# A change to a kernel

A Trainium2 kernel in Tile for eight cores. Each change is traced through the code before it is run; then its result is given, and at the end why.

## The inputs

From the reference program:

~~~python
kernel_name = 'mk_decoder_postln_d1_seqx_r4_c0ace6'
~~~

The reference program's inputs, by name, type and shape, before any split over the cores:

~~~text
x: bfloat16 [4, 512, 256]
ctx_512: bfloat16 [4, 1024, 128]
L0_attn_Wq: bfloat16 [256, 1024]
L0_attn_Wk: bfloat16 [256, 1024]
L0_attn_Wv: bfloat16 [256, 1024]
L0_attn_Wo: bfloat16 [1024, 256]
L0_attn_bo: bfloat16 [256]
L0_xattn_Wk: bfloat16 [256, 256]
L0_xattn_bk: bfloat16 [256]
L0_xattn_Wq: bfloat16 [256, 256]
L0_xattn_bq: bfloat16 [256]
L0_xattn_Wv: bfloat16 [256, 256]
L0_xattn_bv: bfloat16 [256]
L0_xattn_Wck: bfloat16 [128, 256]
L0_xattn_bck: bfloat16 [256]
L0_xattn_Wcq: bfloat16 [256, 256]
L0_xattn_bcq: bfloat16 [256]
L0_xattn_Wcv: bfloat16 [128, 256]
L0_xattn_bcv: bfloat16 [256]
L0_xattn_Wp: bfloat16 [256, 256]
L0_xattn_bp: bfloat16 [256]
L0_ffn_w1: bfloat16 [1024, 256]
L0_ffn_conv_w: bfloat16 [1024, 1, 3]
L0_ffn_conv_b: bfloat16 [1024]
L0_ffn_w2: bfloat16 [256, 1024]
~~~

## The kernel

This version passes the check below. Parts that the changes do not touch are left out, as marked.

~~~python
import ml_dtypes
import numpy as np
import concourse.bass as bass
import concourse.tile as tile
from concourse import mybir
from concourse.libnrt import (
    PhysicalAddress,
    get_dma_mask_from_physical,
    logical_to_physical_core_id,
)
BF = mybir.dt.bfloat16
F16 = mybir.dt.float16
F32 = mybir.dt.float32
ALU = mybir.AluOpType
ACTF = mybir.ActivationFunctionType
# ... lines 16 to 27 left out
def _peer(arm, dst_rank):
# ... lines 29 to 31 left out
    mask = get_dma_mask_from_physical(arm.pa.phys, phys)
    return pa.pnc, pa.rid, mask
def _constants():
    ident = np.eye(128, dtype=np.float32)
    e0 = np.zeros((128, 128), np.float32)
    e0[0, :] = 1.0
# ... lines 38 to 40 left out
    masks = np.zeros((2, 128, 2, 64), np.float32)
    i = np.arange(64)[:, None]
    c = np.arange(64)[None, :]
    for p in range(2):
        masks[p, :64, 0] = i <= c
# ... lines 46 to 52 stand in the diff
    nc = tc.nc
    out = outs[0]
    G = [list(range(8))]
    consts_np, masks_np = _constants()
    ctab = nc.inline_tensor(consts_np, name="ctab")
# ... lines 58 to 65 left out
    ):
# ... lines 67 to 69 left out
        xv = ins["x"][:, :, :].rearrange("b (a kb i two) d -> b two a i kb d", two=2, i=64, a=2)
# ... lines 71 to 77 left out
        def wload(eng, pid, name, key):
            w = t_([128, 2, 512], BF, name)
            eng.dma_start(
                out=w[:],
                in_=ins[key][:, :].rearrange("(k p) n -> p k n", p=128)[:, :, bass.ds((pid % 2) * 512, 512)],
# ... lines 83 to 85 left out
        wk = wload(nc.scalar, pid_ac, "wk", "L0_attn_Wk")
        wq = wload(nc.scalar, pid_ac, "wq", "L0_attn_Wq")
        load_xk(1)
        wv = wload(nc.sync, pid_sp, "wv", "L0_attn_Wv")
        msk = t_([128, 2, 64], BF, "msk")
        nc.gpsimd.dma_start(
            out=msk[:].rearrange("p a b -> p (a b)"), in_=mtab[bass.ds(pid_pl % 2, 1)].squeeze(0)
# ... lines 93 to 114 left out
        for i, nm in enumerate(["bcq", "bq", "bck", "bk", "bv", "bcv"]):
            nc.gpsimd.dma_start(out=bias[:, i, :], in_=ins[f"L0_xattn_{nm}"][:].rearrange("(g p) -> p g", p=128))
# ... lines 117 to 122 left out
        def wload2(eng, name, key):
            w = t_([128, 2, 256], BF, name)
            eng.dma_start(out=w[:], in_=ins[key][:, :].rearrange("(k p) n -> p k n", p=128))
            return w
        wcq = wload2(nc.sync, "wcq", "L0_xattn_Wcq")
        wq2 = wload2(nc.sync, "wq2", "L0_xattn_Wq")
# ... lines 129 to 165 left out
        V2 = [t_([128, 2, 16, 17], BF, f"V2{k}") for k in range(2)]
        for k in range(2):
            nc.gpsimd.memset(V2[k][:, :, :, 16:17], 1.0)
        ones32 = t_([128, 128], F32, "ones32")
        nc.gpsimd.memset(ones32[:], 1.0)
        cbp = t_([128, 1024], BF, "cbp")
        nc.gpsimd.memset(cbp[:], 0.0)
        nc.gpsimd.dma_start(out=cbp[0:1, :], in_=ins["L0_ffn_conv_b"][None, :])
        ident = cst[:, 0:128]
        e0 = cst[:, 128:256]
        hm = cst[:, 256:264]
        hmB = t_([128, 8, 128], BF, "hmB")
        nc.gpsimd.tensor_copy(out=hmB[:], in_=hm.rearrange("p (h o) -> p h o", o=1).to_broadcast([128, 8, 128]))
        ident16 = t_([128, 128], F16, "ident16")
        nc.gpsimd.tensor_copy(out=ident16[:], in_=ident)
        cnt = {"F": 0, "D": 0}
        def nextP(kind):
            cnt[kind] += 1
            bufs = PF if kind == "F" else PD
            return bufs[cnt[kind] % len(bufs)]
# ... lines 186 to 192 left out
        ):
# ... lines 194 to 198 left out
            def send(parts_fn):
                for arm in tc.SwitchCoreId([POOL], n=NARM):
                    r = arm.logical % 8
                    pnc, rid, mask = _peer(arm, r ^ 1)
                    for o, i, sem in parts_fn(r):
                        cc.remote_dma(o, i, remote_sem=sem, pid=pnc, routing_id=rid, dma_engine_mask=mask)
            def psS(name="S"):
                return ps.tile([128, 2, 512], F32, name=name, tag="S")
            def psO(shape, name="O"):
                return ps.tile(shape, F32, name=name, tag="O", bufs=2)
            def psT(shape, dt, name="T"):
                return ps.tile(shape, dt, name=name, tag="T", bufs=2)
            def vcopy(o, i):
                nc.vector.tensor_copy(out=o, in_=i)
            def scopy(o, i):
                nc.scalar.copy(out=o, in_=i)
            def warm(n):
                st = psT([128, 512], F32, "warm")
# ... lines 217 to 238 stand in the diff
                    P = nextP("F")
                    nc.scalar.activation(
                        out=P[:].rearrange("p a b -> p (a b)"),
                        in_=st[:].rearrange("p a b -> p (a b)"),
                        func=ACTF.Exp,
                        scale=scale,
                    )
                else:
                    P = nextP("D")
                    nc.scalar.activation(
                        out=P[:, :, 64:128],
                        in_=st[:].rearrange("p a (h c) -> p (a h) c", h=8),
                        func=ACTF.Exp,
# ... lines 252 to 264 stand in the diff
            xT = [t_([128, 2, 256], BF, f"xT{a}") for a in range(2)]
            def make_xT(a):
                tp = psT([128, 2, 256], BF)
                for k in range(2):
                    for kt in range(2):
                        nc.tensor.transpose(
                            tp[:, kt, k * 128 : k * 128 + 128], xk[a][:, k, kt * 128 : kt * 128 + 128], ident
                        )
                vcopy(xT[a][:], tp[:])
            def proj_bank(a, w, dst, bank, ce, st):
                for j in range(2):
                    hp = 2 * bank + j
                    for kt in range(2):
                        nc.tensor.matmul(
                            st[:, j], w[:, kt, hp * 128 : hp * 128 + 128], xT[a][:, kt], start=kt == 0, stop=kt == 1
                        )
                ce(dst[:, 2 * bank : 2 * bank + 2], st[:])
            def qflat(a):
                return QT[a][:].rearrange("p h k s i -> p h (k s i)")
            def projv(kb, ce):
                a, k = kb // 2, kb % 2
                st = psT([128, 512], F32, "projv")
                for kt in range(2):
                    nc.tensor.matmul(
                        st[:], xT[a][:, kt, k * 128 : k * 128 + 128], wv[:, kt], start=kt == 0, stop=kt == 1
# ... lines 290 to 309 stand in the diff
                        for h in range(2):
                            nc.tensor.matmul(
                                st[:, h, hp * 128 : hp * 128 + 128],
# ... lines 313 to 322 stand in the diff
                    for hp in range(4):
                        for h in range(2):
                            nc.tensor.matmul(
                                st[:, h].rearrange("p (s x c) -> p s x c", s=2, x=4)[:, :, hp, :],
# ... lines 327 to 335 stand in the diff
                if first:
                    Oc[key] = [psO([128, 4, 65]) for _ in range(2)]
                O = Oc[key]
                for j in range(8):
                    seg = (j % 2) * 4 + j // 2 if s is None else (j % 2) * 8 + s * 4 + j // 2
                    nc.tensor.matmul(
                        O[j // 4][:, j % 4, :],
                        P[:, seg, :],
                        V[kb][:, j, :],
                        start=first and j % 4 == 0,
                        stop=last and j % 4 == 3,
                    )
            def l1_norm(key):
                s, t = key
                O = Oc[key]
                On = work.tile([128, 8, 64], BF, name="On")
                for q in range(2):
# ... lines 353 to 355 left out
                    nc.vector.tensor_tensor(
                        out=On[:, 4 * q : 4 * q + 4],
                        in0=O[q][:, :, 0:64],
                        in1=r.to_broadcast([128, 4, 64]),
                        op=ALU.mult,
# ... lines 361 to 366 left out
            qzc = [[t_([128, 8, 128], BF, f"qzc{t}{g}") for g in range(2)] for t in range(2)]
            qzs = [[t_([128, 8, 128], BF, f"qzs{t}{g}") for g in range(2)] for t in range(2)]
            zz = [t_([128, 256], F32, f"zz{t}") for t in range(2)]
            st1 = {}
            def ln_stats(z, name):
# ... lines 372 to 376 left out
                nc.vector.tensor_scalar(out=rs[:], in0=mv[:, 1:2], scalar1=1e-5, scalar2=None, op0=ALU.add)
                nc.gpsimd.tensor_tensor(out=rs[:], in0=rs[:], in1=mhalf[:, 0:1], op=ALU.pow)
                return mv, rs
            def ln_apply(o, z, mv, rs):
                nc.vector.tensor_scalar(
                    out=o, in0=z, scalar1=mv[:, 0:1], scalar2=rs[:], op0=ALU.subtract, op1=ALU.mult
                )
            def transpose2(src):
                tp = psT([128, 2, 128], BF)
                for kt in range(2):
                    nc.tensor.transpose(tp[:, kt], src[:, kt * 128 : kt * 128 + 128], ident)
                return tp
            def g_qproj(wt, bi, t, qz):
                st = psT([128, 2, 128], F32, "q")
                qs = work.tile([128, 2, 128], BF, name="qs")
                for g in range(2):
                    for kt in range(2):
                        nc.tensor.matmul(
                            st[:, g], wt[:, kt, g * 128 : g * 128 + 128], x1To[t][:, kt], start=kt == 0, stop=kt == 1
                        )
                for g in range(2):
                    nc.vector.tensor_scalar(
                        out=qs[:, g], in0=st[:, g], scalar1=bias[:, bi, g : g + 1], scalar2=None, op0=ALU.add
                    )
                for g in range(2):
                    for q in range(2):
                        nc.vector.tensor_tensor(
                            out=qz[g][:, 4 * q : 4 * q + 4],
                            in0=qs[:, g : g + 1].to_broadcast([128, 4, 128]),
                            in1=hmB[:, 4 * q : 4 * q + 4],
                            op=ALU.mult,
                        )
# ... lines 409 to 414 stand in the diff
                OT = work.tile([128, 4, 128], BF, name="OT")
                vcopy(OT[:], tp[:])
                yield
                acc = psT([128, 256], F32, "acc")
                for hp in range(4):
                    nc.tensor.matmul(acc[:], OT[:, hp], wo[:, hp], start=hp == 0, stop=hp == 3)
                if s == 1:
                    snd = work.tile([128, 256], BF, name="snd")
                    vcopy(snd[:], acc[:])
                    send(lambda r: [(rcv1[t][:], snd[:], s_rcv1[t])])
                    cc.wait_inc(s_rcv1[t], 16, acquire=[rcv1[t][:]])
                    nc.gpsimd.tensor_tensor(out=xbr[:, t], in0=xb[:, t], in1=rcv1[t][:], op=ALU.add)
                    return
# ... lines 428 to 433 stand in the diff
                vcopy(x1To[t][:], tp[:])
                send(lambda r: [(x1Tp[t][:], x1To[t][:], s_x1[t])])
                cc.wait_inc(s_x1[t], 16, acquire=[x1Tp[t][:]])
                yield
# ... lines 438 to 443 stand in the diff
            def ctx_half(i, ce=vcopy):
                tp = psT([128, 512], BF)
                for k in range(4):
                    nc.tensor.transpose(tp[:, k * 128 : k * 128 + 128], ctx_sb[:, 4 * i + k], ident)
                ce(ctxT[i][:], tp[:])
            def ctx_k(g, i, act=False):
                st = psT([128, 512], F32, "kc")
                nc.tensor.matmul(st[:], wck[:, g * 128 : g * 128 + 128], ctxT[i][:], start=True, stop=True)
                if act:
                    nc.scalar.activation(out=KcT[g][i][:], in_=st[:], func=ACTF.Identity, bias=bias[:, 2, g : g + 1])
                else:
                    nc.vector.tensor_scalar(
                        out=KcT[g][i][:], in0=st[:], scalar1=bias[:, 2, g : g + 1], scalar2=None, op0=ALU.add
                    )
            def ctx_v(k2, ce=vcopy):
                st = psT([128, 2, 256], F32, "vc")
                for i in range(2):
                    kb = 2 * k2 + i
                    nc.tensor.matmul(
                        st[:, i], ctxT[kb // 4][:, (kb % 4) * 128 : (kb % 4) * 128 + 128], wcv[:], start=True, stop=True
                    )
                ce(Vc[k2][:, :, :, 0:16], st[:].rearrange("p a (h d) -> p a h d", h=16))
            def g_ctx(i):
                ctx_half(i)
                yield
                ctx_k(0, i)
                yield
                ctx_k(1, i)
                yield
                ctx_v(2 * i)
                yield
                ctx_v(2 * i + 1)
                yield
            def g_one(*fs):
                for f in fs:
                    f()
                    yield
            bpv = t_([128, 256], F32, "bpv")
            def g_bpv():
                bvs = t_([128, 2], BF, "bvs")
                nc.gpsimd.tensor_tensor(out=bvs[:], in0=bias[:, 4], in1=bias[:, 5], op=ALU.add)
                bvb = t_([128, 2, 128], BF, "bvb")
                nc.gpsimd.tensor_copy(
                    out=bvb[:], in_=bvs[:].rearrange("p (g o) -> p g o", o=1).to_broadcast([128, 2, 128])
                )
                yield
                st = psT([128, 256], F32, "bpv")
                for kt in range(2):
                    nc.tensor.matmul(st[:], bvb[:, kt], wp[:, kt], start=kt == 0, stop=kt == 1)
                nc.vector.tensor_tensor(out=bpv[:], in0=st[:], in1=bpb[:], op=ALU.add)
# ... lines 494 to 507 stand in the diff
            def pb(w, dst, bank, ce):
# ... lines 509 to 559 stand in the diff
                c0 = base + 16 * t
                r = Rall[:, c0 : c0 + 16].rearrange("p (h o) -> p h o", o=1)
                nc.vector.reciprocal(out=r, in_=O[:, :, 16:17])
                rb = r.to_broadcast([128, 16, 16])
                if first:
                    nc.vector.tensor_tensor(out=y[t][:], in0=O[:, :, 0:16], in1=rb, op=ALU.mult)
                else:
# ... lines 567 to 580 stand in the diff
                    Oc[key] = psO([128, 16, 17])
                O = Oc[key]
                for j in range(n):
                    nc.tensor.matmul(
                        O[:, h0 + j, :], P[:, j, :], vmat[:, h0 + j, :], start=first and j == 0, stop=last and j == n - 1
                    )
            def cross_step(t, kb, g, n_bg):
                def f(P):
                    l2_pv(P, ("c", t), Vc[kb // 2][:, kb % 2], 8 * g, 8, kb == 0 and g == 0, kb == 7 and g == 1)
# ... lines 590 to 596 stand in the diff
                    n_bg,
                )
            x1k = [t_([128, 2, 2, 2, 64], BF, f"x1k{t}") for t in range(2)]
            K2T = [[t_([128, 256], BF, f"K2T{g}{t}") for t in range(2)] for g in range(2)]
            def g_kv2(t):
                for kt in range(2):
                    nc.gpsimd.tensor_copy(
                        out=x1k[t][:, kt, :, 0, :], in_=x1To[t][:, kt].rearrange("p (k i) -> p k i", i=64)
                    )
                    nc.gpsimd.tensor_copy(
                        out=x1k[t][:, kt, :, 1, :], in_=x1Tp[t][:, kt].rearrange("p (k i) -> p k i", i=64)
                    )
                yield
                xf = x1k[t][:].rearrange("p t k s i -> p t (k s i)")
                st = psT([128, 2, 256], F32, "k2")
                for g in range(2):
                    for kt in range(2):
                        nc.tensor.matmul(
                            st[:, g], wk2[:, kt, g * 128 : g * 128 + 128], xf[:, kt], start=kt == 0, stop=kt == 1
                        )
                for g in range(2):
                    nc.vector.tensor_scalar(
                        out=K2T[g][t][:], in0=st[:, g], scalar1=bias[:, 3, g : g + 1], scalar2=None, op0=ALU.add
                    )
                yield
                st = psT([128, 2, 256], F32, "v2")
                for i in range(2):
                    for kt in range(2):
                        nc.tensor.matmul(
                            st[:, i], xf[:, kt, i * 128 : i * 128 + 128], wv2[:, kt], start=kt == 0, stop=kt == 1
# ... lines 627 to 659 stand in the diff
            wsrcs = [w1b[:], w2b[:].rearrange("p a b -> p (a b)")]
            wqi = [t_([128, 256], BF, f"wqi{i}") for i in range(2)]
            wtap = t_([128, 3, 256], BF, "wtap")
            wmine = t_([128, 1024], BF, "wmine")
            def g_wsum():
                for i in range(2):
                    nc.vector.tensor_reduce(
                        out=wsum[:, i : i + 1], in_=wsrcs[i], axis=AX.X, op=ALU.add, apply_absolute_value=True
                    )
                inc = cc.remote_dma_broadcast_einops(wsr[:], wsum[:], remote_sem=s_ws, repeat="R p f -> S p R f")
                cc.wait_inc(s_ws, inc, acquire=[wsr[:]])
                yield
            def g_ffn_weights():
                tot = psT([128, 16], F32, "tot")
                nc.tensor.matmul(tot[:], ones32[:], wsr[:].rearrange("p r f -> p (r f)"), start=True, stop=True)
                ws2 = t_([128, 2], F32, "ws2")
                nc.vector.tensor_reduce(
                    out=ws2[:], in_=tot[:].rearrange("p (r f) -> p f r", f=2), axis=AX.X, op=ALU.add
                )
                yield
                nc.vector.tensor_scalar(
                    out=wmean[:], in0=ws2[:], scalar1=1.0 / 262144, scalar2=1e-5, op0=ALU.mult, op1=ALU.max
                )
                yield
                nc.vector.tensor_scalar(out=thr[:, 0], in0=wmean[:], scalar1=0.5, scalar2=None, op0=ALU.mult)
                nc.vector.tensor_scalar(out=thr[:, 1], in0=wmean[:], scalar1=-0.5, scalar2=None, op0=ALU.mult)
                yield
                negs = []
                for i in range(2):
# ... lines 689 to 692 left out
                    negs.append(neg)
                yield
# ... lines 695 to 703 left out
                yield
                for j in range(3):
                    nc.vector.tensor_scalar(
                        out=wtap[:, j], in0=wqi[0][:], scalar1=cwb[:, j : j + 1], scalar2=None, op0=ALU.mult
                    )
                yield
                tp = psT([128, 8, 128], BF)
                for kt in range(2):
                    for j in range(3):
                        nc.tensor.transpose(tp[:, kt * 3 + j], wtap[:, j, kt * 128 : kt * 128 + 128], ident)
                for dt_ in range(2):
                    nc.tensor.transpose(tp[:, 6 + dt_], wqi[1][:, dt_ * 128 : dt_ * 128 + 128], ident)
                vcopy(wmine[:], tp[:].rearrange("p a b -> p (a b)"))
                inc = cc.remote_dma_broadcast_einops(wall[:], wmine[:], remote_sem=s_wall, repeat="R p f -> S p R f")
                cc.wait_inc(s_wall, inc, acquire=[wall[:]])
                yield
            x2 = [t_([128, 256], F32, f"x2{t}") for t in range(2)]
            xqT = [t_([128, 128, 2], BF, f"xqT{t}") for t in range(2)]
            def g_l2_out(t):
                tp = transpose2(yb[t][:].rearrange("p h d -> p (h d)"))
                yT = work.tile([128, 2, 128], BF, name="yT")
                vcopy(yT[:], tp[:])
                yield
                acc = psT([128, 256], F32, "accp")
                for kt in range(2):
                    nc.tensor.matmul(acc[:], yT[:, kt], wp[:, kt], start=kt == 0, stop=kt == 1)
                z = work.tile([128, 256], F32, name="z2")
                nc.vector.tensor_tensor(out=z[:], in0=acc[:], in1=x1p[t][:], op=ALU.add)
                mv, rs = ln_stats(z[:], "2")
                zc = work.tile([128, 256], F32, name="zc")
                nc.vector.tensor_scalar(out=zc[:], in0=z[:], scalar1=mv[:, 0:1], scalar2=None, op0=ALU.subtract)
                am = work.tile([128, 5], F32, name="am")
                nc.vector.tensor_reduce(
# ... lines 737 to 742 stand in the diff
                nc.vector.reciprocal(out=am[:, 2:3], in_=am[:, 1:2])
                nc.vector.tensor_scalar(
                    out=am[:, 3:4], in0=am[:, 2:3], scalar1=rs[:], scalar2=127.0, op0=ALU.mult, op1=ALU.mult
                )
                nc.vector.tensor_scalar(
# ... lines 748 to 751 left out
                    op0=ALU.mult,
                    op1=ALU.mult,
# ... lines 754 to 756 left out
                nc.vector.tensor_scalar(
                    out=xr[:], in0=zc[:], scalar1=am[:, 3:4], scalar2=MAGIC, op0=ALU.mult, op1=ALU.add
                )
                nc.vector.tensor_scalar(
                    out=xq[:], in0=xr[:], scalar1=MAGIC, scalar2=am[:, 4:5], op0=ALU.subtract, op1=ALU.mult
                )
                yield
                tp = transpose2(xq)
                vcopy(xqT[t][:], tp[:].rearrange("p k c -> p c k"))
                def wparts(r):
                    o = (1 if r % 2 else 0) + 128 * t
                    return [(W[:, o : o + 128, :], xqT[t][:], s_w[t])]
                send(wparts)
# ... lines 770 to 826 stand in the diff
            for hh in range(2):
                ffn_mm(0, hh, 2)
            for hh in range(2):
                ffn_mm(1, hh, 0)
                ffn_mm(1, hh, 2)
            h2, hx = {}, {}
            def ffn_act(t):
                hm2 = work.tile([128, 2], F32, name="hm2")
# ... lines 835 to 846 stand in the diff
                    )
                hm_ = work.tile([128, 4], F32, name="hmx")
                nc.vector.tensor_tensor(out=hm_[:, 0:1], in0=hm2[:, 0:1], in1=hm2[:, 1:2], op=ALU.max)
                nc.vector.tensor_scalar(
                    out=hm_[:, 1:2], in0=hm_[:, 0:1], scalar1=2e-5, scalar2=1.0 / 127, op0=ALU.max, op1=ALU.mult
                )
                nc.vector.reciprocal(out=hm_[:, 2:3], in_=hm_[:, 1:2])
                nc.vector.tensor_scalar(
                    out=hm_[:, 3:4],
                    in0=hm_[:, 1:2],
                    scalar1=wmean[:, 1:2],
                    scalar2=0.5,
                    op0=ALU.mult,
                    op1=ALU.mult,
                )
# ... lines 862 to 868 stand in the diff
                    nc.vector.tensor_scalar(
                        out=hr[:], in0=h2[t, hh][:], scalar1=hx[t][:, 2:3], scalar2=MAGIC, op0=ALU.mult, op1=ALU.add
                    )
                    hrs.append(hr)
                for hh in range(2):
                    tp = psT([128, 4, 128], F16, "ht")
                    for ho in range(4):
                        nc.tensor.transpose(tp[:, ho], hrs[hh][:, ho * 128 : ho * 128 + 128], ident16[:])
                    hq = work.tile([128, 4, 128], BF, name=f"hq{hh}")
# ... lines 878 to 884 stand in the diff
                            stop=hh == 1 and ho == 3,
                        )
# ... lines 887 to 893 stand in the diff
                ln_apply(ob[:], z3[:], mv, rs)
                for arm in tc.SwitchCoreId([POOL], n=NARM):
                    r = arm.logical % 8
                    if r:
                        pnc, rid, mask = _peer(arm, 0)
                        cc.remote_dma(
                            Gt[t][:, r, :], ob[:], remote_sem=s_g[t], pid=pnc, routing_id=rid, dma_engine_mask=mask
# ... lines 901 to 920 left out
~~~

## The check

Each version is built for the chip and then run in the instruction-level simulator with its race detector on. The run must end, and the outputs must be finite and agree with the reference within bounds. A version can fail by a data race, a semaphore race, a deadlock, NaN or inf, wrong values, a read of memory that it has not written, or a refusal by the build. The simulator fills memory that was never written with NaN and refuses most reads of bytes that still belong to an earlier tile. Tile gives a tile its slot at its first write; tiles of one tag take their slots in the order in which the code first writes them, while other ready work may be reordered; a deadlock over slots is found when the kernel is built.

## Change 1, to the kernel above

~~~diff
--- before.py
+++ after.py
@@ -46,7 +46,6 @@
         masks[p, 64:, 0] = i <= c + p - 1
         masks[p, :64, 1] = i <= c - p
         masks[p, 64:, 1] = i <= c
-    masks = (masks - 1.0) * 1e9
     bf = ml_dtypes.bfloat16
     return np.concatenate([ident, e0, hm], 1).astype(bf), masks.reshape(2, 128, 128).astype(bf)
 def kernel(tc, ins, outs):
@@ -217,22 +216,25 @@
                 for i in range(n):
                     nc.tensor.matmul(st[:], wz[:, 0:128], wz[:], start=True, stop=True)
             bgq = []
-            turn = [0]
             def bg(n):
-                for _ in range(n):
-                    if not bgq:
+                for g in list(bgq):
+                    if n <= 0:
                         return
-                    turn[0] += 1
-                    g = bgq[turn[0] % min(2, len(bgq))]
                     try:
-                        next(g)
+                        cost = next(g)
                     except StopIteration:
                         bgq.remove(g)
+                        continue
+                    n -= 1 if cost is None else cost
+            def drain():
+                while bgq:
+                    bg(99)
             def run(g):
                 for _ in g:
                     pass
             pend = []
-            def step(score, kind, scale, pvs, n_bg):
+            now = [0]
+            def step(score, kind, scale, pvs, n_bg, mask=None):
                 st = psS()
                 score(st)
                 if kind == "F":
@@ -252,13 +254,30 @@
                         scale=scale,
                     )
                 bg(n_bg)
-                flush()
-                pend.extend([(f, P) for f in pvs])
+                flush(now[0])
+                lag = 1
+                if mask is not None:
+                    def apply(P):
+                        if kind == "F":
+                            v = P[:, :, 0:64]
+                            m = mask.rearrange("p (o c) -> p o c", o=1).to_broadcast([128, 8, 64])
+                        else:
+                            v = P[:, :, 64:128].rearrange("p (a s h) c -> p a s h c", a=2, s=2)
+                            m = mask
+                        if kind == "F":
+                            nc.vector.tensor_tensor(out=v, in0=v, in1=m, op=ALU.mult)
+                        else:
+                            for a in range(2):
+                                nc.vector.tensor_tensor(out=v[:, a], in0=v[:, a], in1=m, op=ALU.mult)
+                    pend.append((now[0] + 1, apply, P))
+                    lag = 2
+                pend.extend([(now[0] + lag, f, P) for f in pvs])
+                now[0] += 1
                 return P
-            def flush():
-                todo = list(pend)
-                pend.clear()
-                for f, P in todo:
+            def flush(upto=1 << 30):
+                todo = [e for e in pend if e[0] <= upto]
+                pend[:] = [e for e in pend if e[0] > upto]
+                for _, f, P in sorted(todo, key=lambda e: e[0]):
                     f(P)
             KT = [t_([128, 4, 256], BF, f"KT{a}") for a in range(2)]
             QT = [t_([128, 4, 2, 2, 64], BF, f"QT{a}") for a in range(2)]
@@ -290,20 +309,8 @@
                     )
                 ce(V[kb][:, :, 0:64], st[:].rearrange("p (h d) -> p h d", h=8))
             Rall = t_([128, 96], F32, "Rall")
-            def mask_full(st, m):
-                for bank in range(2):
-                    nc.tensor.matmul(
-                        st[:, bank].rearrange("p (h c) -> p h c", h=4)[:, :, 0:64],
-                        ident,
-                        m.rearrange("p (o c) -> p o c", o=1).to_broadcast([128, 4, 64]),
-                        start=False,
-                        stop=True,
-                    )
-            def mask_diag(st, m):
-                for bank in range(2):
-                    nc.tensor.matmul(
-                        st[:, bank].rearrange("p (a h c) -> p a h c", a=2, h=4), ident, m, start=False, stop=True
-                    )
+            def mask4(m, n):
+                return m.rearrange("p (s o) c -> p s o c", o=1).to_broadcast([128, n, 4, 64])
             def l1_score(s, kb, t):
                 def score(st):
                     for hp in range(4):
@@ -313,10 +320,8 @@
                                 KT[kb // 2][64 * h : 64 * h + 64, hp, (kb % 2) * 128 : (kb % 2) * 128 + 128],
                                 QT[t][64 * h : 64 * h + 64, hp, :, s, :],
                                 start=hp == 0,
-                                stop=kb != 2 * t and hp == 3,
+                                stop=hp == 3,
                             )
-                    if kb == 2 * t:
-                        mask_full(st, msk[:, s])
                 return score
             def l1_diag_score(t):
                 def score(st):
@@ -327,9 +332,8 @@
                                 KT[t][64 * h : 64 * h + 64, hp, 128:256],
                                 QT[t][64 * h : 64 * h + 64, hp, 1, :, :],
                                 start=hp == 0,
-                                stop=False,
+                                stop=hp == 3,
                             )
-                    mask_diag(st, msk[:].rearrange("p s (o c) -> p s o c", o=1).to_broadcast([128, 2, 4, 64]))
                 return score
             Oc = {}
             def l1_pv(P, key, kb, s, first, last):
@@ -409,6 +413,7 @@
                     yield
             def g_l1(key, On):
                 s, t = key
+                yield 0
                 tp = psT([128, 4, 128], BF)
                 for hp in range(4):
                     nc.tensor.transpose(tp[:, hp], On[:, 2 * hp : 2 * hp + 2].rearrange("p a b -> p (a b)"), ident)
@@ -428,6 +433,7 @@
                 nc.vector.tensor_tensor(out=zz[t][:], in0=acc[:], in1=xbr[:, t], op=ALU.add)
                 mv, rs = ln_stats(zz[t][:], "1")
                 yield
+                yield 0
                 x1b = work.tile([128, 256], BF, name="x1b")
                 ln_apply(x1b[:], zz[t][:], mv, rs)
                 tp = transpose2(x1b)
@@ -438,6 +444,9 @@
                 yield from g_qproj(wcq, 0, t, qzc[t])
                 x1 = work.tile([128, 256], F32, name="x1")
                 ln_apply(x1[:], zz[t][:], mv, rs)
+                if t == 0:
+                    yield
+                    yield from g_bpv()
                 nc.gpsimd.tensor_tensor(out=x1p[t][:], in0=x1[:], in1=bpv[:], op=ALU.add)
             ctxT = [t_([128, 512], BF, f"ctxT{i}") for i in range(2)]
             KcT = [[t_([128, 512], BF, f"KcT{g}{i}") for i in range(2)] for g in range(2)]
@@ -494,14 +503,10 @@
                 yield
             warm(11)
             make_xT(0)
-            stK, stQ = psS("pk"), psS("pq")
             for bank in range(2):
-                proj_bank(
-                    0, wk, KT[0][:], bank, scopy, stK[:, bank].rearrange("p (a b) -> p a b", a=2)
-                )
-                proj_bank(
-                    0, wq, qflat(0), bank, vcopy, stQ[:, bank].rearrange("p (a b) -> p a b", a=2)
-                )
+                pt = psT if bank == 0 else lambda sh, dt, nm: psO(sh, nm)
+                proj_bank(0, wk, KT[0][:], bank, scopy, pt([128, 2, 256], F32, "pk"))
+                proj_bank(0, wq, qflat(0), bank, vcopy, pt([128, 2, 256], F32, "pq"))
             make_xT(1)
             for t in range(2):
                 nc.gpsimd.tensor_tensor(out=xb[:, t], in0=xo[:, t], in1=bob[:], op=ALU.add)
@@ -509,51 +514,46 @@
                 return lambda: proj_bank(1, w, dst, bank, ce, psT([128, 2, 256], F32, "proj"))
             def finish(key):
                 bgq.insert(0, g_l1(key, l1_norm(key)))
-            bgq.append(
-                g_one(
-                    lambda: projv(0, vcopy),
-                    pb(wq, qflat(1), 0, vcopy),
-                    lambda: projv(1, vcopy),
-                    pb(wq, qflat(1), 1, vcopy),
-                )
-            )
-            step(l1_score(1, 0, 0), "F", 0.125, [lambda P: l1_pv(P, (1, 0), 0, None, True, False)], 1)
+            bgq.append(g_one(lambda: projv(0, vcopy), lambda: projv(1, vcopy)))
+            bgq.append(g_one(pb(wq, qflat(1), 0, vcopy), pb(wq, qflat(1), 1, vcopy)))
+            mf = [msk[:, s_] for s_ in range(2)]
+            md = mask4(msk[:], 2)
+            m2 = msk[:, 0:1, :].to_broadcast([128, 8, 64]).rearrange("p (s h) c -> p s h c", s=2)
+            step(l1_score(1, 0, 0), "F", 0.125, [lambda P: l1_pv(P, (1, 0), 0, None, True, False)], 2, mf[1])
             def d0(P):
                 l1_pv(P, (1, 0), 1, 1, False, True)
                 finish((1, 0))
-            PD0 = step(l1_diag_score(0), "D", 0.125, [d0], 2)
+            PD0 = step(l1_diag_score(0), "D", 0.125, [d0], 2, md)
             def f0(P):
                 l1_pv(P, (0, 0), 0, None, True, False)
                 l1_pv(PD0, (0, 0), 1, 0, False, True)
                 finish((0, 0))
-            step(l1_score(0, 0, 0), "F", 0.125, [f0], 2)
+            step(l1_score(0, 0, 0), "F", 0.125, [f0], 2, mf[0])
             bgq.append(
                 g_one(
                     pb(wk, KT[1][:], 0, scopy),
                     pb(wk, KT[1][:], 1, scopy),
-                    lambda: projv(2, vcopy),
-                    lambda: projv(3, vcopy),
                 )
             )
-            bgq.append(g_bpv())
+            bgq.append(g_one(lambda: projv(2, vcopy), lambda: projv(3, vcopy)))
             bgq.append(g_ctx(0))
-            def pv_t1(s, kb):
+            def pv_t1(s, kb, first):
                 def f(P):
-                    l1_pv(P, (s, 1), kb, None, kb == 0, False)
+                    l1_pv(P, (s, 1), kb, None, first, False)
                 return f
             for kb in range(3):
-                step(l1_score(1, kb, 1), "F", 0.125, [pv_t1(1, kb)], 3)
+                step(l1_score(1, kb, 1), "F", 0.125, [pv_t1(1, kb, kb == 0)], 2, mf[1] if kb == 2 else None)
             def d1(P):
                 l1_pv(P, (1, 1), 3, 1, False, True)
                 finish((1, 1))
-            PD1 = step(l1_diag_score(1), "D", 0.125, [d1], 3)
-            for kb in range(2):
-                step(l1_score(0, kb, 1), "F", 0.125, [pv_t1(0, kb)], 3)
+            PD1 = step(l1_diag_score(1), "D", 0.125, [d1], 2, md)
+            step(l1_score(0, 2, 1), "F", 0.125, [pv_t1(0, 2, True)], 2, mf[0])
+            step(l1_score(0, 0, 1), "F", 0.125, [pv_t1(0, 0, False)], 2)
             def f1(P):
-                l1_pv(P, (0, 1), 2, None, False, False)
+                l1_pv(P, (0, 1), 1, None, False, False)
                 l1_pv(PD1, (0, 1), 3, 0, False, True)
                 finish((0, 1))
-            step(l1_score(0, 2, 1), "F", 0.125, [f1], 3)
+            step(l1_score(0, 1, 1), "F", 0.125, [f1], 2)
             y = [t_([128, 16, 16], F32, f"y{t}") for t in range(2)]
             yb = [t_([128, 16, 16], BF, f"yb{t}") for t in range(2)]
             def l2_norm(O, t, base, first):
@@ -567,14 +567,10 @@
                     tmp = work.tile([128, 16, 16], F32, name="ytmp")
                     nc.vector.tensor_tensor(out=tmp[:], in0=O[:, :, 0:16], in1=rb, op=ALU.mult)
                     nc.vector.tensor_tensor(out=yb[t][:], in0=y[t][:], in1=tmp[:], op=ALU.add)
-            def l2_score(kmat, qz, mask):
+            def l2_score(kmat, qz):
                 def score(st):
                     for bank in range(2):
-                        nc.tensor.matmul(
-                            st[:, bank], kmat, qz[:, 4 * bank : 4 * bank + 4, :], start=True, stop=mask is None
-                        )
-                    if mask is not None:
-                        mask_full(st, mask)
+                        nc.tensor.matmul(st[:, bank], kmat, qz[:, 4 * bank : 4 * bank + 4, :], start=True, stop=True)
                 return score
             def l2_pv(P, key, vmat, h0, n, first, last):
                 if first:
@@ -590,7 +586,7 @@
                     if kb == 7 and g == 1:
                         l2_norm(Oc[("c", t)], t, 32, True)
                 step(
-                    l2_score(KcT[g][kb // 4][:, (kb % 4) * 128 : (kb % 4) * 128 + 128], qzc[t][g], None),
+                    l2_score(KcT[g][kb // 4][:, (kb % 4) * 128 : (kb % 4) * 128 + 128], qzc[t][g]),
                     "F",
                     0.25,
                     [f],
@@ -627,33 +623,30 @@
                         )
                 vcopy(V2[t][:, :, :, 0:16], st[:].rearrange("p a (h d) -> p a h d", h=16))
                 yield
-            def self_step(t, kb, g, n_bg):
+            def self_step(t, kb, g, n_bg, first, last):
                 def f(P):
-                    l2_pv(P, ("s", t), V2[kb // 2][:, kb % 2], 8 * g, 8, kb == 0 and g == 0, False)
+                    l2_pv(P, ("s", t), V2[kb // 2][:, kb % 2], 8 * g, 8, first, last)
+                    if last:
+                        l2_norm(Oc[("s", t)], t, 64, False)
                 step(
-                    l2_score(
-                        K2T[g][kb // 2][:, (kb % 2) * 128 : (kb % 2) * 128 + 128],
-                        qzs[t][g],
-                        msk[:, 0] if kb == 2 * t else None,
-                    ),
+                    l2_score(K2T[g][kb // 2][:, (kb % 2) * 128 : (kb % 2) * 128 + 128], qzs[t][g]),
                     "F",
                     0.25,
                     [f],
                     n_bg,
-                )
-            def self_diag_step(t, n_bg):
+                    msk[:, 0] if kb == 2 * t else None,
+                )
+            def self_diag_step(t, n_bg, last):
                 def score(st):
                     for g in range(2):
                         nc.tensor.matmul(
-                            st[:, g], K2T[g][t][:, 128:256], qzs[t][g][:, :, 64:128], start=True, stop=False
+                            st[:, g], K2T[g][t][:, 128:256], qzs[t][g][:, :, 64:128], start=True, stop=True
                         )
-                    mask_diag(
-                        st, msk[:, 0].rearrange("p (s o c) -> p s o c", s=1, o=1).to_broadcast([128, 2, 4, 64])
-                    )
                 def f(P):
-                    l2_pv(P, ("s", t), V2[t][:, 1], 0, 16, False, True)
-                    l2_norm(Oc[("s", t)], t, 64, False)
-                step(score, "D", 0.25, [f], n_bg)
+                    l2_pv(P, ("s", t), V2[t][:, 1], 0, 16, False, last)
+                    if last:
+                        l2_norm(Oc[("s", t)], t, 64, False)
+                step(score, "D", 0.25, [f], n_bg, m2)
             wsum = t_([128, 2], F32, "wsum")
             wmean = t_([128, 2], F32, "wmean")
             thr = t_([128, 2, 2], F32, "thr")
@@ -737,6 +730,7 @@
                     out=am[:, 0:1], in_=zc[:], axis=AX.X, op=ALU.max, apply_absolute_value=True
                 )
                 yield
+                yield 0
                 nc.vector.tensor_scalar(
                     out=am[:, 1:2], in0=am[:, 0:1], scalar1=rs[:], scalar2=1e-5, op0=ALU.mult, op1=ALU.max
                 )
@@ -770,57 +764,58 @@
                 cc.wait_inc(s_w[t], 16, acquire=[W[:]])
                 nc.vector.tensor_scalar(out=x2[t][:], in0=zc[:], scalar1=rs[:], scalar2=None, op0=ALU.mult)
                 yield
-            while len(bgq) > 1:
-                bg(1)
+            drain()
             bgq.append(g_ctx(1))
-            bgq.append(g_qproj(wq2, 1, 0, qzs[0]))
-            bgq.append(g_kv2(0))
-            bgq.append(g_wsum())
             for kb in range(8):
                 for g in range(2):
                     cross_step(0, kb, g, 2)
-            while bgq:
-                bg(1)
+                    if (kb, g) == (3, 1):
+                        bgq.append(g_qproj(wq2, 1, 0, qzs[0]))
+                        bgq.append(g_kv2(0))
+                        bgq.append(g_wsum())
+            drain()
             bgq.append(g_ffn_weights())
-            self_step(0, 0, 0, 1)
-            self_step(0, 0, 1, 1)
-            self_diag_step(0, 1)
-            bgq.append(g_qproj(wq2, 1, 1, qzs[1]))
-            bgq.append(g_kv2(1))
+            self_step(0, 0, 0, 1, True, False)
+            self_step(0, 0, 1, 1, False, False)
+            self_diag_step(0, 1, True)
             for kb in range(8):
                 for g in range(2):
                     cross_step(1, kb, g, 1)
                     if (kb, g) == (1, 0):
                         bgq.append(g_l2_out(0))
-            while bgq:
-                bg(1)
-            for kb in range(3):
+                    if (kb, g) == (4, 0):
+                        bgq.append(g_qproj(wq2, 1, 1, qzs[1]))
+                        bgq.append(g_kv2(1))
+            drain()
+            for g in range(2):
+                self_step(1, 2, g, 0, g == 0, False)
+            self_diag_step(1, 0, False)
+            for kb in range(2):
                 for g in range(2):
-                    self_step(1, kb, g, 0)
-            self_diag_step(1, 0)
+                    self_step(1, kb, g, 0, False, kb == 1 and g == 1)
             flush()
             stf = {}
             def ffn_mm(t, hh, j):
                 c0 = t * 128
-                st = stf[t]
                 for kt in range(2):
                     lhs = (W[:, c0 : c0 + 128, kt], xqT[t][:, :, kt], W[:, c0 + 1 : c0 + 129, kt])[j]
                     rhs = wall[:, hh * 4 : hh * 4 + 4, (kt * 3 + j) * 128 : (kt * 3 + j) * 128 + 128]
-                    nc.tensor.matmul(st[:, hh], lhs, rhs, start=False, stop=(kt == 1 and j == 2))
+                    nc.tensor.matmul(stf[t, hh], lhs, rhs, start=False, stop=(kt == 1 and j == 2))
             def ffn_bias(t, hh):
-                nc.tensor.matmul(stf[t][:, hh], e0, cbp[:, hh * 512 : hh * 512 + 512], start=True, stop=False)
+                nc.tensor.matmul(stf[t, hh], e0, cbp[:, hh * 512 : hh * 512 + 512], start=True, stop=False)
+            warm(4)
             lo = g_l2_out(1)
             next(lo)
             next(lo)
-            stf[0] = psS("ffn")
+            sb = [psS("ffn") for _ in range(2)]
             for hh in range(2):
+                stf[0, hh] = sb[hh][:, 0]
                 ffn_bias(0, hh)
                 ffn_mm(0, hh, 1)
                 ffn_mm(0, hh, 0)
-            stf[1] = psS("ffn")
             for hh in range(2):
+                stf[1, hh] = psO([128, 512], "ffn")[:]
                 ffn_bias(1, hh)
-            next(lo)
             run(lo)
             for hh in range(2):
                 ffn_mm(1, hh, 1)
@@ -835,12 +830,12 @@
                 ths = []
                 for hh in range(2):
                     th = work.tile([128, 512], F32, name=f"th{hh}")
-                    nc.scalar.activation(out=th[:], in_=stf[t][:, hh], func=ACTF.Tanh, scale=0.5)
+                    nc.scalar.activation(out=th[:], in_=stf[t, hh], func=ACTF.Tanh, scale=0.5)
                     ths.append(th)
                 for hh in range(2):
                     h2[t, hh] = work.tile([128, 512], F32, name=f"h2{hh}")
                     nc.vector.scalar_tensor_tensor(
-                        out=h2[t, hh][:], in0=ths[hh][:], scalar=1.0, in1=stf[t][:, hh], op0=ALU.add, op1=ALU.mult
+                        out=h2[t, hh][:], in0=ths[hh][:], scalar=1.0, in1=stf[t, hh], op0=ALU.add, op1=ALU.mult
                     )
                     nc.vector.tensor_reduce(
                         out=hm2[:, hh : hh + 1], in_=h2[t, hh][:], axis=AX.X, op=ALU.max, apply_absolute_value=True
@@ -862,7 +857,7 @@
                 hx[t] = hm_
             fo = {}
             def ffn_quant(t):
-                fo[t] = psO([128, 256], "fo")
+                fo[t] = sb[t][:, 1, 0:256]
                 hrs = []
                 for hh in range(2):
                     hr = work.tile([128, 512], F16, name=f"hr{hh}")
@@ -878,7 +873,7 @@
                     nc.scalar.activation(out=hq[:], in_=tp[:], func=ACTF.Copy, bias=-MAGIC)
                     for ho in range(4):
                         nc.tensor.matmul(
-                            fo[t][:],
+                            fo[t],
                             hq[:, ho],
                             wall[:, hh * 4 + ho, 768:1024],
                             start=hh == 0 and ho == 0,
@@ -887,7 +882,7 @@
             def ffn_out(t):
                 z3 = work.tile([128, 256], F32, name="z3")
                 nc.vector.scalar_tensor_tensor(
-                    out=z3[:], in0=fo[t][:], scalar=hx[t][:, 3:4], in1=x2[t][:], op0=ALU.mult, op1=ALU.add
+                    out=z3[:], in0=fo[t], scalar=hx[t][:, 3:4], in1=x2[t][:], op0=ALU.mult, op1=ALU.add
                 )
                 mv, rs = ln_stats(z3[:], "3")
                 ob = t_([128, 256], BF, f"ob{t}")
~~~

### Trace

1. Hunks in order.
 - Constants: `masks` stays 0/1 instead of 0/-1e9.
 - `bg` gives each generator at most one turn per call, with costs; `drain` is new. `step`/`flush` get timestamps, a `mask`, and a Vector multiply on P (SBUF, bf16).
 - `mask_full`/`mask_diag` go; score `stop` flags move; `mask4` is new.
 - `g_l1` gets `yield 0` twice, and `g_bpv` moves inside it.
 - First projections use tags T and O instead of S. Layer-1 steps are reordered.
 - `l2_score` loses its mask, `self_step` gets first/last flags and `self_diag_step` a last flag. `g_l2_out` gets `yield 0`.
 - Background appends move. FFN accumulators: `sb` (tag S) bank 0 and two O tiles; `fo` lies in `sb[t]` bank 1.

2. Mask shapes. F: `P[:, :, 0:64]` is [128,8,64], and the mask [128,64] is broadcast to it. The removed code masked columns 0:64 of each of 4 segments in 2 banks, the same 8 segments. D: 16 segments split a=2, s=2, h=4. `l1_pv` reads `(j % 2) * 8 + s * 4 + j // 2`, the same split, and `md` varies over s. `m2` repeats `msk[:, 0]` over 8 heads, matching the self diagonal. Each D multiply has three free dims; the Trainium skill's page on scalar operands gives `s3s3d3_tt` three 3-D patterns, so the loop over `a` keeps it in reach. Output and in0 coincide exactly, all bf16 in SBUF from partition 0.

3. Mask meaning. exp(score) times 0 equals the old exp(-huge). The masked exponent is now of an ordinary score, finite like its neighbours. The ones columns in V and V2 sum P after the multiply, provided the multiply is traced before the PV.

4. Does any PV run before its multiply? A masked step at time n queues apply at n+1 and PV at n+2.
 - Step 0 (F): apply 1, PV 2. Step 1 (D0): apply 2, d0 3. Step 2 (F): apply 3, f0 4. Step 3: pv(1,1) kb0 at 4. Step 4: kb1 at 5. Step 5 (masked): apply 6, PV 7. Step 6 (D1): apply 7, d1 8. Step 7 (masked): apply 8, PV 9. Step 8: PV 9. Step 9: f1 10.
 - The sort is stable, so at 4 f0 precedes kb0, and at 9 block 2 (`first`) precedes block 0. PD0 is masked at 2 and read at 3 and 4; PD1 is masked at 7 and read at 8 and 10. All follow their masks.

5. O slots (2). `pk`/`pq` of bank 1 take both and are evacuated; then key (1,0) at time 2, normalised at 3 by d0; (0,0) opens at 4 and is normalised in the same call by `finish`; (1,1) opens after it at 4, closes at 8; (0,1) opens at 9, closes at 10 inside the first cross step; ("c",0) opens at 11. `l1_norm` runs when `finish` is called, so every reader precedes the next first write. No cycle.

6. P buffer reuse. The F tile of step 2 is read by f0 at flush 4, after the exps of steps 3 and 4 were traced. Steps 7, 8, 9 repeat this: three F tiles live at once. The length of `PF` is in left-out lines. With two the wrong P would be read; nothing printed says two. Undecided, carried as the main risk. D tiles: PD0 is read by 4, D1 is made at 6; PD1 is read at 10, the next D is much later.

7. Projection readiness. Step 0 `bg(2)`: projv(0), Q bank 0. Step 1: projv(1), Q bank 1. Step 2: both end. V[0] is read at 2, V[1] at 3, QT[1] at step 3. Step 3: K bank 0, projv(2). Step 4: `g_l1(1,0)` costs 0, then K bank 1, projv(3). Step 5 scores block 2 with KT[1]: both banks are there. V[2] is read at 7, V[3] at 8.

8. Is `xbr[:, 0]` written before `zz[0]` reads it, with `g_l1(0,0)` inserted in front of `g_l1(1,0)`? Step 4: (1,0) takes `yield 0`. Step 5: (0,0) takes `yield 0`, (1,0) transposes. Step 6: (0,0) transposes, (1,0) runs to its `return` and writes `xbr[:, 0]`. Step 7: (0,0) reads it. The added zero-cost turn keeps the order. For t=1, (1,1) is drained before f1 inserts (0,1).

9. `bpv`: `if t == 0:` runs `g_bpv` before `x1p[0]`; `g_l1(0,0)` is emptied by the first `drain()`, before (0,1) exists, so `x1p[1]` also reads a written `bpv`. `g_bpv` and `bpv` are bound before any generator runs.

10. Cross(0): `qzc[0]`, KcT[..][0] and Vc[0..1] are complete after the drain. `g_ctx(1)` has five turns, taken at cross steps 0 to 4; block 4 is scored at step 8. `g_qproj(wq2, 1, 0, …)`, `g_kv2(0)` and `g_wsum` follow and are drained before self(0).

11. Self(0) diagonal PV is at b+1, where b is the first cross(1) step; it precedes ("c",1)'s first PV in the list and ends with `l2_norm`, writing `yb[0]`. `g_l2_out(0)` is appended after cross step b+2. `bg(1)` may delay it behind `g_ffn_weights`; the drain finishes both.

12. Self(1): order block 2 g0, g1, then diagonal and block 0 g0 at a+4, later block 1 g1. `first` sits on g0: its start clears the bank's bits, and heads 8–15 overwrite on first touch, as the PSUM page states for a non-first matmul on clear bits. `last` on (1,1) runs at a+7 in `flush()`, followed by the norm. F, F, D, F needs only two F tiles.

13. Score groups: each head pair writes its own columns, start only at hp 0, bank h per row group. Removing the mask matmul leaves `stop=hp == 3`; data unaffected.

14. FFN: `sb` takes two S slots as the former `ffn` tiles did; `psO([128, 512])` is 2 KiB, one bank; both O slots are free after the ("c",1) and ("s",1) norms. `fo[t]` in bank 1 begins with start=True, which clears only that bank, so `stf[0, t]` in bank 0 survives. Does PE write a bank that ScalarE or VectorE reads? Banks 0 and 1 differ, and Tile tracks the tile by bank.

15. `lo`: two `next` calls reach the reduce's yield, then `run(lo)` completes it; the old third `next` is absorbed. `W` is read for j=2 only after it.

16. Weighing: no printed line reads an unwritten or unmasked value, and no slot cycle appears. The riskiest new access is the F tile held over two later exps, whose list length is unseen; next is the `xbr` order, closed by `yield 0`. The forecast is a pass; failing that, wrong values from P reuse.

Verdict before the run: it passes the check (chance of passing: 79 in 100).

### Result

The version passed the check.

## Why change 1 passed

A near version read memory that it had not written, or went out of bounds:

~~~text
concourse.bass_interp.WorkerFailure: Worker process crashed during simulation: 1 (exit code 1), 2 (exit code 1), 3 (exit code 1), 4 (exit code 1), 5 (exit code 1), 6 (exit code 1), 7 (exit code 1), 8 (exit code 1)
Worker 1 raised RuntimeError: Attempt to read data for sbuf tensor QT1_223 (id: 63) accessed memory that's uninitialized
(The other workers' errors are in this exception's `raised`, and on stderr.)
~~~

From that version to this one:

~~~diff
--- before.py
+++ after.py
@@ -515,16 +515,10 @@
             def finish(key):
                 bgq.insert(0, g_l1(key, l1_norm(key)))
-            bgq.append(
-                g_one(
-                    lambda: projv(0, vcopy),
-                    pb(wq, qflat(1), 0, vcopy),
-                    lambda: projv(1, vcopy),
-                    pb(wq, qflat(1), 1, vcopy),
-                )
-            )
+            bgq.append(g_one(lambda: projv(0, vcopy), lambda: projv(1, vcopy)))
+            bgq.append(g_one(pb(wq, qflat(1), 0, vcopy), pb(wq, qflat(1), 1, vcopy)))
             mf = [msk[:, s_] for s_ in range(2)]
             md = mask4(msk[:], 2)
             m2 = msk[:, 0:1, :].to_broadcast([128, 8, 64]).rearrange("p (s h) c -> p s h c", s=2)
-            step(l1_score(1, 0, 0), "F", 0.125, [lambda P: l1_pv(P, (1, 0), 0, None, True, False)], 1, mf[1])
+            step(l1_score(1, 0, 0), "F", 0.125, [lambda P: l1_pv(P, (1, 0), 0, None, True, False)], 2, mf[1])
             def d0(P):
                 l1_pv(P, (1, 0), 1, 1, False, True)
@@ -540,8 +534,7 @@
                     pb(wk, KT[1][:], 0, scopy),
                     pb(wk, KT[1][:], 1, scopy),
-                    lambda: projv(2, vcopy),
-                    lambda: projv(3, vcopy),
                 )
             )
+            bgq.append(g_one(lambda: projv(2, vcopy), lambda: projv(3, vcopy)))
             bgq.append(g_ctx(0))
             def pv_t1(s, kb, first):
~~~

The easiest place to break is the feeding of layer 1. The new `bg` walks `for g in list(bgq):`, so a generator gets at most one turn per call, however large `n` is. `step` also traces `score(st)` before `bg(n_bg)`. The fourth step, `l1_score(1, 0, 1)`, reads `QT[1]` for `hp` 0 to 3, so both query banks must be written in the three calls before it.

Here two generators wait and the first step passes 2. Call one runs `projv(0)` and Q bank 0, call two `projv(1)` and Q bank 1, and call three finds both finished.

The near version put all four tasks in one `g_one`. Its three calls ran `projv(0)`, Q bank 0 and `projv(1)`. Bank 1, head pairs `hp` 2 and 3, would come only in the fourth step's `bg`, after that step's score. The message agrees: `sbuf tensor QT1_223` "accessed memory that's uninitialized". Raising the budget alone would not have helped, since a lone generator still moves once per call. The one-turn rule comes from the code, the unwritten read from the message.

The line that keeps it right is `bgq.append(g_one(pb(wq, qflat(1), 0, vcopy), pb(wq, qflat(1), 1, vcopy)))`.

On a chip. No chip run of this version is shown, and a pass in the simulator leaves that open.

The trace in hindsight. The forecast was right. Step 7 decided it: its turn-by-turn count of `QT[1]` is correct and is the count that fails in the near version. Step 6 left open the length of `PF`, which is in left-out lines; three F tiles are live at once, so the pass makes a list of two unlikely. Step 16 is false where it says the `xbr` order is "closed by `yield 0`": without that yield, (1,0) transposes in step 4 and writes `xbr[:, 0]` in step 5, while (0,0) transposes in step 5 and reads it in step 6. The lead of one step closes it. Step 8 gives the yield the same credit in "The added zero-cost turn keeps the order"; its turn count is right, but the order holds without that turn. Step 16 also named the unseen list and the `xbr` order as the risks and left out the `QT[1]` timing, the place that did break nearby.

To carry over. When a background scheduler changes to one turn per generator per call, recount which call writes each buffer against the first score that reads it, remembering that `step` traces the score before `bg`.
